# A change to a kernel

A Trainium2 kernel in Tile for eight cores. Each change is traced through the code before it is run; then its result is given, and at the end why.

## The inputs

The reference program's inputs, by name, type and shape, before any split over the cores:

~~~text
x: bfloat16 [8, 512, 32, 32]
L0_conv_norm_w: bfloat16 [512]
L0_conv_norm_b: bfloat16 [512]
L0_conv_qkv_w: bfloat16 [1536, 512]
L0_conv_qkv_b: bfloat16 [1536]
L0_conv_proj_w: bfloat16 [512, 512]
L0_conv_proj_b: bfloat16 [512]
L1_conv_gn_gamma: bfloat16 [512]
L1_conv_gn_beta: bfloat16 [512]
L1_conv_wq: bfloat16 [512, 512]
L1_conv_bq: bfloat16 [512]
L1_conv_wk: bfloat16 [512, 512]
L1_conv_bk: bfloat16 [512]
L1_conv_wv: bfloat16 [512, 512]
L1_conv_bv: bfloat16 [512]
L1_conv_wo: bfloat16 [512, 512]
L1_conv_bo: bfloat16 [512]
~~~

## The kernel

This version passes the check below.

~~~python
import math
from concourse import mybir
from concourse.libnrt import PhysicalAddress, get_dma_mask_from_physical, logical_to_physical_core_id
AF = mybir.ActivationFunctionType
ALU = mybir.AluOpType
BF = mybir.dt.bfloat16
F32 = mybir.dt.float32
AX = mybir.AxisListType
C = 512
N = 1024
CT = 4
NH = 8
HD = 64
MT = N // 128
def input_shard_spec():
    return {"x": (("core_a", "core_b", "hbm"), None, None, None)}
def _select(nc, t, ncol, base, step, mult, op, fill):
    nc.gpsimd.affine_select(
        out=t, in_=t, compare_op=op, fill=fill, base=base, pattern=[[step, ncol]], channel_multiplier=mult
    )
def kernel(tc, ins, outs):
    nc = tc.nc
    out = outs[0]
    x_d = ins["x"][0].rearrange("(t p) h w -> p t (h w)", p=128)
    outv = out.rearrange("b (t p) h w -> b p t (h w)", p=128)
    mm = nc.tensor.matmul
    V, A, G, S = nc.vector, nc.scalar, nc.gpsimd, nc.sync
    keep = tc.sbuf_pool(name="keep", bufs=1)
    psum = tc.psum_pool(name="psum", bufs=1)
    with keep as kp, psum as pp:
        def ring(dt=F32, shape=(128, 2, 512)):
            return pp.tile(list(shape), dt, name="r", tag="r", bufs=3)
        def small():
            return pp.tile([128, 16], F32, name="oS", tag=("oA", "oB")[next(tog) % 2], bufs=1)
        tog = iter(range(100000))
        x = kp.tile([128, CT, N], BF, name="x")
        y = kp.tile([128, CT, N], BF, name="y")
        kk = kp.tile([128, CT, N], BF, name="kk")
        vv = kp.tile([128, MT, C], BF, name="vv")
        yz = kp.tile([128, CT, N], BF, name="yz")
        AT = kp.tile([128, CT, C], BF, name="AT")
        WovT = kp.tile([128, CT, C], BF, name="WovT")
        wpT = kp.tile([128, CT, C], BF, name="wpT")
        vnames = [
            ("L0_conv_norm_w", 4), ("L0_conv_norm_b", 4), ("L0_conv_qkv_b", 12), ("L0_conv_proj_b", 4),
            ("L1_conv_gn_gamma", 4), ("L1_conv_gn_beta", 4), ("L1_conv_bq", 4), ("L1_conv_bv", 4), ("L1_conv_bo", 4),
        ]
        nv = sum(n for _, n in vnames)
        vraw = kp.tile([nv, 128], BF, name="vraw")
        vec = kp.tile([128, nv], BF, name="vec")
        vecf = kp.tile([128, nv], F32, name="vecf")
        ident = kp.tile([128, 128], BF, name="ident")
        grp = kp.tile([128, 128], F32, name="grp")
        ones = kp.tile([128, 128], BF, name="ones")
        onesf = kp.tile([128, 128], F32, name="onesf")
        def sm(name, shape, dt=F32):
            return kp.tile([128] + list(shape), dt, name=name)
        LO, HI = 1e-20, 1e20
        rcs = kp.tile([128, 72], F32, name="rcs")
        flags = kp.tile([1, 8, 8], F32, name="flags")
        anybad = kp.tile([1, 1], mybir.dt.int32, name="anybad")
        offs = {}
        o = 0
        for nm, n in vnames:
            offs[nm] = o
            o += n
        def col(nm, t, n=1, f=True):
            return (vecf if f else vec)[:, offs[nm] + t:offs[nm] + t + n]
        with tc.sbuf_pool(name="l0", bufs=1) as lp, tc.manual_schedule(engines={mybir.EngineType.PE}):
            h = lp.tile([128, CT, N], BF, name="h")
            q = lp.tile([128, CT, N], BF, name="q")
            k = lp.tile([128, CT, N], BF, name="k")
            va = lp.tile([128, MT, NH, HD + 1], BF, name="va")
            wT = lp.tile([128, CT, 3 * C], BF, name="wT")
            wk = lp.tile([128, CT, C], BF, name="wk")
            wq = lp.tile([128, CT, C], BF, name="wq")
            wv = lp.tile([128, CT, C], BF, name="wv")
            woT = lp.tile([128, CT, C], BF, name="woT")
            wqT = lp.tile([128, CT, C], BF, name="wqT")
            wvT = lp.tile([128, CT, C], BF, name="wvT")
            wk_d = ins["L1_conv_wk"].rearrange("(t p) c -> p t c", p=128)
            wq_d = ins["L1_conv_wq"].rearrange("(t p) c -> p t c", p=128)
            for t in range(CT):
                (S, A)[t % 2].dma_start(out=x[:, t, :], in_=x_d[:, t, :])
            for nm, n in vnames:
                G.dma_start(out=vraw[offs[nm]:offs[nm] + n, :], in_=ins[nm].rearrange("(t p) -> t p", p=128))
            S.dma_start(out=wk[:, 0:2, :], in_=wk_d[:, 0:2, :])
            A.dma_start(out=wq[:, 0:2, :], in_=wq_d[:, 0:2, :])
            S.dma_start(out=wk[:, 2:4, :], in_=wk_d[:, 2:4, :])
            A.dma_start(out=wq[:, 2:4, :], in_=wq_d[:, 2:4, :])
            wqkv = ins["L0_conv_qkv_w"]
            for lo, hi in ((0, 2 * C), (2 * C, 3 * C)):
                for t in range(CT):
                    S.dma_start_transpose(out=wT[:, t, lo:hi], in_=wqkv[lo:hi, t * 128:(t + 1) * 128])
            S.dma_start(out=wv[:], in_=ins["L1_conv_wv"].rearrange("(t p) c -> p t c", p=128))
            for nm, dst in (("L1_conv_wo", woT), ("L0_conv_proj_w", wpT), ("L1_conv_wq", wqT), ("L1_conv_wv", wvT)):
                for t in range(CT):
                    S.dma_start_transpose(out=dst[:, t, :], in_=ins[nm][:, t * 128:(t + 1) * 128])
            G.memset(ident[:], 1.0)
            _select(nc, ident[:], 128, 0, -1, 1, ALU.is_equal, 0.0)
            G.memset(grp[:], 1.0 / 16.0)
            for g in range(8):
                sl = grp[:, g * 16:(g + 1) * 16]
                _select(nc, sl, 16, -16 * g, 0, 1, ALU.is_ge, 0.0)
                _select(nc, sl, 16, 16 * g + 15, 0, -1, ALU.is_ge, 0.0)
            G.memset(ones[:], 1.0)
            G.memset(onesf[:], 1.0)
            G.memset(va[:, :, :, HD:HD + 1], 1.0)
            mhalf = kp.tile([128, 8], F32, name="mhalf")
            G.memset(mhalf[:], -0.5)
            st2 = sm("st2", [CT, 2])
            for t in (0, 2, 3):
                bs = lp.tile([128, 2, 6], F32, name="bs", bufs=4)
                for j in range(2):
                    V.bn_stats(bs[:, j, :], x[:, t, j * 512:(j + 1) * 512])
                ag = lp.tile([128, 2], F32, name="ag", bufs=4)
                V.bn_aggr(ag[:], bs[:].rearrange("p a b -> p (a b)"))
                V.tensor_copy(st2[:, t, 0:1], ag[:, 0:1])
                V.scalar_tensor_tensor(st2[:, t, 1:2], ag[:, 0:1], ag[:, 0:1], ag[:, 1:2], ALU.mult, ALU.add)
            jx = lp.tile([128, N], BF, name="jx", bufs=2)
            A.activation(jx[:], x[:, 1, :], AF.Copy, scale=1.0 / N, accum_out=st2[:, 1, 0:1])
            jx = lp.tile([128, N], BF, name="jx", bufs=2)
            A.activation(jx[:], x[:, 1, :], AF.Square, scale=1.0 / math.sqrt(N), accum_out=st2[:, 1, 1:2])
            psa = [ring(), ring()]
            def a_mm(ot):
                for ct in range(CT):
                    mm(psa[ct // 2][:, ct % 2, :], lhsT=wk[:, ot, ct * 128:(ct + 1) * 128], rhs=wq[:, ot, :], start=ot == 0, stop=ot == CT - 1)
            a_mm(0)
            pg = pp.tile([128, 16], F32, name="pg", tag="oB", bufs=1)
            mm(pg[:, 0:8], lhsT=grp[:], rhs=st2[:].rearrange("p a b -> p (a b)"), start=True, stop=True)
            a_mm(1)
            pt = pp.tile([128, nv], BF, name="pt", tag="oA", bufs=1)
            nc.tensor.transpose(pt[:], vraw[:], ident[0:nv, 0:nv])
            a_mm(2)
            a_mm(3)
            gm = sm("gm", [CT, 2])
            V.tensor_copy(gm[:].rearrange("p a b -> p (a b)"), pg[:, 0:8])
            var = sm("var", [CT])
            V.scalar_tensor_tensor(var[:], gm[:, :, 0], -1.0, gm[:, :, 0], ALU.mult, ALU.mult)
            V.tensor_tensor(var[:], gm[:, :, 1], var[:], ALU.add)
            V.tensor_scalar(var[:], var[:], 0.0, 1e-5, ALU.max, ALU.add)
            V.tensor_copy(vecf[:], pt[:])
            V.tensor_copy(vec[:], vecf[:])
            rs = sm("rs", [CT])
            G.tensor_tensor(rs[:], var[:], mhalf[:, 0:CT], ALU.pow)
            sc = sm("sc", [CT])
            sh = sm("sh", [CT])
            V.tensor_tensor(sc[:], rs[:], col("L0_conv_norm_w", 0, 4), ALU.mult)
            V.tensor_tensor(sh[:], gm[:, :, 0], sc[:], ALU.mult)
            V.tensor_tensor(sh[:], col("L0_conv_norm_b", 0, 4), sh[:], ALU.subtract)
            for t in range(CT):
                V.tensor_scalar(h[:, t, :], x[:, t, :], sc[:, t:t + 1], sh[:, t:t + 1], ALU.mult, ALU.add)
            for ct in range(CT):
                A.activation(AT[:, ct, :], psa[ct // 2][:, ct % 2, :], AF.Copy, scale=col("L1_conv_gn_gamma", ct))
            def u_qk(is_k, t, ch):
                def f(ps):
                    base = C if is_k else 0
                    for c in range(CT):
                        mm(ps, lhsT=wT[:, c, base + t * 128:base + (t + 1) * 128], rhs=h[:, c, ch * 512:(ch + 1) * 512], start=c == 0, stop=c == CT - 1)
                    yield
                    if is_k:
                        V.tensor_copy(k[:, t, ch * 512:(ch + 1) * 512], ps)
                    else:
                        V.tensor_scalar(q[:, t, ch * 512:(ch + 1) * 512], ps, col("L0_conv_qkv_b", t), None, ALU.add)
                return f
            def u_v(m):
                def f(ps):
                    for c in range(CT):
                        mm(ps, lhsT=h[:, c, m * 128:(m + 1) * 128], rhs=wT[:, c, 2 * C:3 * C], start=c == 0, stop=c == CT - 1)
                    yield
                    V.tensor_copy(va[:, m, :, 0:HD], ps.rearrange("p (a b) -> p a b", b=HD))
                return f
            def u_wov(ct):
                def f(ps):
                    for ot in range(CT):
                        mm(ps, lhsT=wv[:, ot, ct * 128:(ct + 1) * 128], rhs=woT[:, ot, :], start=ot == 0, stop=ot == CT - 1)
                    yield
                    V.tensor_scalar(WovT[:, ct, :], ps, col("L1_conv_gn_gamma", ct), None, ALU.mult)
                return f
            def run(*units):
                ps = ring()
                gens = [u(ps[:, i, :]) for i, u in enumerate(units)]
                for _ in range(2):
                    for g in gens:
                        next(g, None)
            gb = sm("gb", [CT, 2], BF)
            eq = sm("eq", [CT, 2], BF)
            ev = sm("ev", [CT, 2], BF)
            wu = sm("wu", [CT, 2], BF)
            zz = sm("zz", [CT, 2])
            pbm = sm("pbm", [CT])
            m0 = sm("m0", [1])
            msum = sm("msum", [1])
            def vec_a():
                V.tensor_reduce(msum[:], gm[:, :, 0], AX.X, ALU.add)
                ps = ring()
                mm(ps[:, 0, 0:1], lhsT=onesf[:], rhs=msum[:], start=True, stop=True)
                V.tensor_scalar(m0[:], ps[:, 0, 0:1], 1.0 / C, None, ALU.mult)
                for ct in range(CT):
                    for c in range(CT):
                        mm(ps[:, 1, ct:ct + 1], lhsT=wpT[:, c, ct * 128:(ct + 1) * 128], rhs=col("L0_conv_qkv_b", 8 + c, 1, False), start=(ct == 0 and c == 0), stop=c == CT - 1, skip_group_check=True)
                V.tensor_tensor(pbm[:], ps[:, 1, 0:4], col("L0_conv_proj_b", 0, 4), ALU.add)
                V.tensor_scalar(pbm[:], pbm[:], m0[:], None, ALU.subtract)
            def vec_b():
                V.tensor_copy(gb[:, :, 0], col("L1_conv_gn_gamma", 0, 4, False))
                V.tensor_copy(gb[:, :, 1], col("L1_conv_gn_beta", 0, 4, False))
                ps = ring()
                for i, (dst, wt_, bn) in enumerate(((eq, wqT, "L1_conv_bq"), (ev, wvT, "L1_conv_bv"))):
                    for ot in range(CT):
                        for c in range(CT):
                            mm(ps[:, i, ot * 2:ot * 2 + 2], lhsT=wt_[:, c, ot * 128:(ot + 1) * 128], rhs=gb[:, c, :], start=(c == 0 and ot == 0), stop=c == CT - 1, skip_group_check=True)
                    V.tensor_copy(dst[:, :, 0], ps[:, i, 0:8:2])
                    V.tensor_tensor(dst[:, :, 1], ps[:, i, 1:8:2], col(bn, 0, 4), ALU.add)
            def vec_c():
                ps = ring()
                for i, (wt_, e) in enumerate(((wk, eq), (woT, ev))):
                    for ct in range(CT):
                        for ot in range(CT):
                            mm(ps[:, i, ct * 2:ct * 2 + 2], lhsT=wt_[:, ot, ct * 128:(ct + 1) * 128], rhs=e[:, ot, :], start=(ct == 0 and ot == 0), stop=ot == CT - 1, skip_group_check=True)
                V.tensor_tensor(wu[:], ps[:, 0, 0:8].rearrange("p (a b) -> p a b", b=2), col("L1_conv_gn_gamma", 0, 4).unsqueeze(2).to_broadcast([128, CT, 2]), ALU.mult)
                V.tensor_copy(zz[:].rearrange("p a b -> p (a b)"), ps[:, 1, 0:8])
            on = {}
            oT = {}
            acc = {}
            def qk2(half, p, g):
                pes = []
                ss = [ring(), ring()]
                for i in range(2):
                    m = 2 * g + i
                    for hh in range(2):
                        r = slice(hh * 64, hh * 64 + 64)
                        mm(ss[i][:, hh, :], lhsT=k[r, p, m * 128:(m + 1) * 128], rhs=q[r, p, half * 512:(half + 1) * 512], start=True, stop=True)
                for i in range(2):
                    pe = lp.tile([128, 2, 512], BF, name="pe", bufs=6)
                    A.activation(pe[:], ss[i][:], AF.Exp, scale=1.0 / math.sqrt(HD))
                    pes.append(pe)
                return pes
            def pv2(half, p, g, pes):
                if g == 0:
                    acc[0] = pp.tile([128, 4, HD + 1], F32, name="oA", tag="oA", bufs=1)
                    acc[1] = pp.tile([128, 4, HD + 1], F32, name="oB", tag="oB", bufs=1)
                for i in range(2):
                    m = 2 * g + i
                    for hh in range(2):
                        for nt in range(4):
                            mm(acc[hh][:, nt, :], lhsT=pes[i][:, hh, nt * 128:(nt + 1) * 128], rhs=va[:, m, 2 * p + hh, :],
                               start=(m == 0 and nt == 0), stop=m == MT - 1, skip_group_check=True)
                if g == 3:
                    for hh in range(2):
                        i = ((half * 4 + p) * 2 + hh) * 4
                        rc = rcs[:, i:i + 4]
                        V.reciprocal(rc, acc[hh][:, :, HD])
                        V.tensor_tensor(
                            on[half][:, :, (2 * p + hh) * HD:(2 * p + hh + 1) * HD], acc[hh][:, :, 0:HD],
                            rc.unsqueeze(2).to_broadcast([128, 4, HD]), ALU.mult)
            def otr(half, ps_):
                pt = ring(BF, (128, 2, 1024))
                for i, p in enumerate(ps_):
                    for nt in range(4):
                        nc.tensor.transpose(pt[:, i, nt * 128:(nt + 1) * 128], on[half][:, nt, p * 128:(p + 1) * 128], ident[:])
                for i, p in enumerate(ps_):
                    V.tensor_copy(oT[half][:, p, :], pt[:, i, 0:512])
            ysum = sm("ysum", [8])
            ysq = sm("ysq", [8])
            def u_po(half, t):
                def f(ps):
                    for c in range(CT):
                        mm(ps, lhsT=wpT[:, c, t * 128:(t + 1) * 128], rhs=oT[half][:, c, :], start=c == 0, stop=c == CT - 1)
                    yield
                    sl = slice(half * 512, (half + 1) * 512)
                    i = half * 4 + t
                    V.scalar_tensor_tensor(y[:, t, sl], ps, pbm[:, t:t + 1], x[:, t, sl], ALU.add, ALU.add, accum_out=ysum[:, i:i + 1])
                    jk = lp.tile([128, 512], BF, name="jk", bufs=2)
                    A.activation(jk[:], y[:, t, sl], AF.Square, accum_out=ysq[:, i:i + 1])
                return f
            def u_lk(half, t, act=False):
                def f(ps):
                    sl = slice(half * 512, (half + 1) * 512)
                    for c in range(CT):
                        mm(ps, lhsT=AT[:, c, t * 128:(t + 1) * 128], rhs=y[:, c, sl], start=c == 0, stop=c == CT - 1)
                    yield
                    if act:
                        A.activation(kk[:, t, sl], ps, AF.Copy, scale=col("L1_conv_gn_gamma", t))
                    else:
                        V.tensor_scalar(kk[:, t, sl], ps, col("L1_conv_gn_gamma", t), None, ALU.mult)
                return f
            def u_lv(jt):
                def f(ps):
                    for c in range(CT):
                        mm(ps, lhsT=y[:, c, jt * 128:(jt + 1) * 128], rhs=WovT[:, c, :], start=c == 0, stop=c == CT - 1)
                    yield
                    A.copy(vv[:, jt, :], ps)
                return f
            def U(*units):
                return lambda: run(*units)
            run(u_qk(True, 0, 0), u_qk(False, 0, 0))
            run(u_v(0), u_v(1))
            fill = {
                (0, 0, 0): [U(u_qk(True, 0, 1), u_v(2))],
                (0, 0, 1): [U(u_v(3), u_v(4))],
                (0, 0, 2): [U(u_v(5), u_qk(True, 1, 0))],
                (0, 0, 3): [U(u_v(6), u_v(7)), U(u_qk(False, 1, 0))],
                (0, 1, 0): [U(u_qk(True, 1, 1))],
                (0, 1, 1): [U(u_qk(True, 2, 0))],
                (0, 1, 2): [U(u_qk(False, 2, 0))],
                (0, 1, 3): [U(u_qk(True, 2, 1))],
                (0, 2, 0): [U(u_qk(True, 3, 0))],
                (0, 2, 1): [U(u_qk(False, 3, 0))],
                (0, 2, 2): [U(u_qk(True, 3, 1))],
                (0, 2, 3): [U(u_qk(False, 0, 1))],
                (0, 3, 0): [U(u_wov(0))],
                (0, 3, 1): [vec_a],
                (0, 3, 2): [U(u_wov(1))],
                (0, 3, 3): [U(u_qk(False, 1, 1))],
                (1, 0, 0): [U(u_wov(2))],
                (1, 0, 1): [lambda: otr(0, [0, 1])],
                (1, 0, 2): [lambda: otr(0, [2, 3])],
                (1, 0, 3): [U(u_po(0, 0))],
                (1, 1, 0): [U(u_qk(False, 2, 1))],
                (1, 1, 1): [U(u_po(0, 1))],
                (1, 1, 2): [U(u_po(0, 2))],
                (1, 1, 3): [U(u_qk(False, 3, 1))],
                (1, 2, 0): [U(u_po(0, 3))],
                (1, 2, 1): [U(u_wov(3))],
                (1, 2, 2): [vec_b],
                (1, 2, 3): [U(u_lk(0, 0))],
                (1, 3, 0): [vec_c],
                (1, 3, 1): [lambda: otr(1, [0, 1])],
                (1, 3, 2): [U(u_lk(0, 1))],
            }
            seq = [(hf, p, g) for hf in range(2) for p in range(4) for g in range(4)]
            prev = None
            for hf in range(2):
                on[hf] = lp.tile([128, 4, C], BF, name="on", bufs=2)
                oT[hf] = lp.tile([128, CT, 512], BF, name="oT", bufs=2)
            for st in seq:
                pes = qk2(*st)
                if prev is not None:
                    pv2(*prev[0], prev[1])
                for f in fill.get(st, []):
                    f()
                prev = (st, pes)
            run(u_lk(0, 2), u_lk(0, 3))
            pv2(*prev[0], prev[1])
            run(u_lv(0), u_lv(1))
            otr(1, [2, 3])
            run(u_lv(2), u_lv(3))
            run(u_po(1, 0), u_po(1, 1))
            run(u_po(1, 2), u_po(1, 3))
            run(u_lk(1, 0), u_lk(1, 1, True))
            run(u_lk(1, 2), u_lk(1, 3, True))
            s2 = sm("s2", [2])
            V.tensor_reduce(s2[:, 0:1], ysum[:], AX.X, ALU.add)
            V.tensor_reduce(s2[:, 1:2], ysq[:], AX.X, ALU.add)
            ps = small()
            mm(ps[:, 0:2], lhsT=onesf[:], rhs=s2[:], start=True, stop=True)
            tot = sm("tot", [2])
            V.tensor_scalar(tot[:], ps[:, 0:2], 1.0 / (C * N), None, ALU.mult)
            v1 = sm("v1", [1])
            V.tensor_tensor(v1[:], tot[:, 0:1], tot[:, 0:1], ALU.mult)
            V.tensor_tensor(v1[:], tot[:, 1:2], v1[:], ALU.subtract)
            V.tensor_scalar(v1[:], v1[:], 0.0, 1e-5, ALU.max, ALU.add)
            rstd = sm("rstd", [1])
            G.tensor_tensor(rstd[:], v1[:], mhalf[:, 0:1], ALU.pow)
            rsc = sm("rsc", [1])
            V.tensor_scalar(rsc[:], rstd[:], 1.0 / math.sqrt(C), None, ALU.mult)
            esc = sm("esc", [1])
            V.tensor_tensor(esc[:], rstd[:], rsc[:], ALU.mult)
            nmr = sm("nmr", [1])
            V.tensor_scalar(nmr[:], tot[:, 0:1], rstd[:], -1.0, ALU.mult, ALU.mult)
            ps = small()
            for jt in range(MT):
                for c in range(CT):
                    mm(ps[:, jt * 2:jt * 2 + 2], lhsT=y[:, c, jt * 128:(jt + 1) * 128], rhs=wu[:, c, :], start=(jt == 0 and c == 0), stop=c == CT - 1, skip_group_check=True)
            kd = sm("kd", [16])
            V.tensor_copy(kd[:], ps[:])
            kb = sm("kb", [MT])
            V.scalar_tensor_tensor(kb[:], kd[:, 0:16:2], nmr[:], kd[:, 1:16:2], ALU.mult, ALU.add)
            V.tensor_scalar(kb[:], kb[:], rsc[:], None, ALU.mult)
            zc = sm("zc", [CT])
            V.scalar_tensor_tensor(zc[:], zz[:, :, 0], nmr[:], zz[:, :, 1], ALU.mult, ALU.add)
            V.scalar_tensor_tensor(zc[:], zc[:], m0[:], col("L1_conv_bo", 0, 4), ALU.add, ALU.add)
            for t in range(CT):
                V.tensor_scalar(yz[:, t, :], y[:, t, :], zc[:, t:t + 1], None, ALU.add)
        WS = [256, 256, 256, 256]
        GR = [2, 2, 2, 1]
        P, SP = mybir.EngineType.Pool, mybir.EngineType.SP
        with tc.sbuf_pool(name="l1", bufs=1, reuse_waits="tile") as lp, tc.manual_schedule(engines={mybir.EngineType.PE}):
            pieces = []
            i0 = 0
            for ch, W in enumerate(WS):
                for t0 in range(0, CT, GR[ch]):
                    pieces.append((ch, i0, W, t0, GR[ch]))
                i0 += W
            res = [lp.tile([128, g, W], BF, name=f"res{i}") for i, (ch, i0, W, t0, g) in enumerate(pieces)]
            every = [lp.tile([128, 8, g * W], BF, name=f"every{i}") for i, (ch, i0, W, t0, g) in enumerate(pieces)]
            rank0 = [list(range(8))]
            p1 = {}
            pa = {}
            R = {}
            def qk(ch, gs=(0, 1, 2, 3)):
                W = WS[ch]
                isl = slice(sum(WS[:ch]), sum(WS[:ch]) + W)
                if 0 in gs:
                    p1[ch] = lp.tile([128, MT, W], BF, name="p1", bufs=3)
                    pa[ch] = lp.tile([128, W], F32, name="pa", bufs=3)
                for g in gs:
                    s = ring()
                    for i in range(2):
                        jt = 2 * g + i
                        for c in range(CT):
                            mm(s[:, i, 0:W], lhsT=kk[:, c, jt * 128:(jt + 1) * 128], rhs=y[:, c, isl], start=c == 0, stop=c == CT - 1)
                    for i in range(2):
                        jt = 2 * g + i
                        A.activation(p1[ch][:, jt, :], s[:, i, 0:W], AF.Exp, scale=esc[:], bias=kb[:, jt:jt + 1])
                        if jt == 1:
                            V.tensor_tensor(pa[ch][:], p1[ch][:, 0, :], p1[ch][:, 1, :], ALU.add)
                        elif jt > 1:
                            V.tensor_tensor(pa[ch][:], pa[ch][:], p1[ch][:, jt, :], ALU.add)
            def denom(ch):
                W = WS[ch]
                accb = lp.tile([128, W], BF, name="accb", bufs=2)
                V.tensor_copy(accb[:], pa[ch][:])
                R[ch] = lp.tile([128, W], F32, name="R", bufs=2)
                ps = pp.tile([128, 16], F32, name="oS", tag="oA", bufs=1)
                for it in range(W // 128):
                    mm(ps[:, it:it + 1], lhsT=accb[:, it * 128:(it + 1) * 128], rhs=ones[:, 0:1], start=it == 0, stop=True, skip_group_check=True)
                rc = lp.tile([128, 4], F32, name="rc1", bufs=2)
                ro = 64 + sum(WS[:ch]) // 128
                V.reciprocal(rcs[:, ro:ro + W // 128], ps[:, 0:W // 128])
                V.tensor_scalar(rc[:, 0:W // 128], rcs[:, ro:ro + W // 128], rstd[:], None, ALU.mult)
                dg = lp.tile([128, 4, 128], BF, name="dg", bufs=2)
                for it in range(W // 128):
                    V.tensor_scalar(dg[:, it, :], ident[:], rc[:, it:it + 1], None, ALU.mult)
                return dg
            def bcast(ch, dg):
                W = WS[ch]
                psr = pp.tile([128, 512], F32, name="oR", tag="oB", bufs=1)
                mm(psr[:, 0:W], lhsT=ones[:], rhs=dg[:].rearrange("p a b -> p (a b)")[:, 0:W], start=True, stop=True)
                A.copy(R[ch][:], psr[:, 0:W])
            def pv(ch, ts):
                W = WS[ch]
                i0 = sum(WS[:ch])
                ps = ring()
                for i, t in enumerate(ts):
                    for jt in range(MT):
                        mm(ps[:, i, 0:W], lhsT=vv[:, jt, t * 128:(t + 1) * 128], rhs=p1[ch][:, jt, :], start=jt == 0, stop=jt == MT - 1)
                return ps
            def fin(ch, ps, ts):
                W = WS[ch]
                i0 = sum(WS[:ch])
                for i, t in enumerate(ts):
                    tm = lp.tile([128, W], BF, name="tm", bufs=4)
                    V.tensor_tensor(tm[:], ps[:, i, 0:W], R[ch][:], ALU.mult)
                    j = next(n for n, pc in enumerate(pieces) if pc[0] == ch and pc[3] <= t < pc[3] + pc[4])
                    V.tensor_tensor(res[j][:, t - pieces[j][3], :], tm[:], yz[:, t, i0:i0 + W], ALU.add)
            with tc.collective(replica_groups=rank0, shared_outs=[e[:] for e in every] + [flags[:]], sems=len(pieces) + 1) as cc:
                def send(j):
                    ch, i0, W, t0, g = pieces[j]
                    for arm in tc.SwitchCoreId([P, SP], n=128):
                        rank = arm.logical % 8
                        if rank:
                            dst = PhysicalAddress.from_phys(logical_to_physical_core_id(arm.logical - rank, arm.node_id_4, trn_type="TRN2"))
                            mask = get_dma_mask_from_physical(arm.pa.phys, dst.phys)
                            engs = [e for e in range(16) if mask >> e & 1][-8:]
                            cc.remote_dma(every[j][:, rank, :], res[j][:].rearrange("p a b -> p (a b)"), remote_sem=cc.sems[j], pid=dst.pnc, routing_id=dst.rid, dma_engine_mask=sum(1 << e for e in engs))
                        else:
                            if j == 0:
                                cc.wait_entry_barrier(synchronizes=[e[:] for e in every])
                            S.dma_start(out=outv[0][:, t0:t0 + g, i0:i0 + W], in_=res[j][:])
                            cc.wait_inc(cc.sems[j], 56, acquire=[every[j][:]])
                            for t in range(g):
                                S.dma_start(
                                    out=outs[0][1:8].rearrange("b (t p) h w -> p b t (h w)", p=128)[:, :, t0 + t, i0:i0 + W],
                                    in_=every[j][:, 1:8, t * W:(t + 1) * W])
                def emit(ch, halves=(0, 1)):
                    if 0 in halves:
                        dg = denom(ch)
                    for hv in halves:
                        ts = [2 * hv, 2 * hv + 1]
                        ps = pv(ch, ts)
                        if hv == 0:
                            bcast(ch, dg)
                        fin(ch, ps, ts)
                        for j, pc in enumerate(pieces):
                            if pc[0] == ch and pc[3] in ts:
                                send(j)
                qk(0)
                run(u_lv(4), u_lv(5))
                run(u_lv(6), u_lv(7))
                emit(0)
                qk(1)
                qk(2, (0, 1))
                emit(1)
                qk(2, (2, 3))
                qk(3, (0, 1))
                emit(2, (0,))
                qk(3, (2, 3))
                emit(2, (1,))
                emit(3)
                ck = lp.tile([128, 72], F32, name="ck")
                V.tensor_scalar(ck[:], rcs[:], LO, HI, ALU.max, ALU.min)
                V.tensor_tensor(ck[:], ck[:], rcs[:], ALU.is_equal)
                good = lp.tile([128, 1], F32, name="good")
                V.tensor_reduce(good[:], ck[:], AX.X, ALU.min)
                ps = pp.tile([128, 16], F32, name="oS", tag="oA", bufs=1)
                mm(ps[0:1, 0:1], lhsT=good[:], rhs=onesf[:, 0:1], start=True, stop=True)
                bad = lp.tile([1, 8], F32, name="bad")
                V.tensor_scalar(bad[:], ps[0:1, 0:1].to_broadcast([1, 8]), 127.5, None, ALU.is_lt)
                cc.remote_dma_broadcast_einops(flags[:], bad[:], remote_sem=cc.sems[len(pieces)], repeat="R p f -> S p R f")
                cc.wait_inc(cc.sems[len(pieces)], 16, acquire=[flags[:]])
                fsum = lp.tile([1, 1], F32, name="fsum")
                V.tensor_reduce(fsum[:], flags[:].rearrange("p a b -> p (a b)"), AX.X, ALU.add)
                V.tensor_copy(anybad[:], fsum[:])
        with tc.If(nc.values_load(anybad[0:1, 0:1], min_val=0, max_val=64) > 0):
            with tc.sbuf_pool(name="sp", bufs=1) as lp:
                def load_t(src):
                    raw = lp.tile([128, CT, C], BF, name="raw", bufs=2)
                    S.dma_start(out=raw[:], in_=src.rearrange("(t p) c -> p t c", p=128))
                    w = lp.tile([128, CT, C], BF, name="w", bufs=2)
                    for t in range(CT):
                        ps = ring(BF, (128, 2, 1024))
                        for ot in range(CT):
                            nc.tensor.transpose(ps[:, 0, ot * 128:(ot + 1) * 128], raw[:, ot, t * 128:(t + 1) * 128], ident[:])
                        V.tensor_copy(w[:, t, :], ps[:, 0, 0:512])
                    return w
                def linear(w, src, evac):
                    for t in range(CT):
                        for ch in range(2):
                            ps = ring()
                            for c in range(CT):
                                mm(ps[:, 0, :], lhsT=w[:, c, t * 128:(t + 1) * 128], rhs=src[:, c, ch * 512:(ch + 1) * 512], start=c == 0, stop=c == CT - 1)
                            evac(t, slice(ch * 512, (ch + 1) * 512), ps[:, 0, :])
                def values(w, src, dst):
                    for m in range(MT):
                        ps = ring()
                        for c in range(CT):
                            mm(ps[:, 0, :], lhsT=src[:, c, m * 128:(m + 1) * 128], rhs=w[:, c, :], start=c == 0, stop=c == CT - 1)
                        V.tensor_copy(dst[:, m, :], ps[:, 0, :])
                def probs(terms, scale):
                    s = ring()
                    for ch in range(2):
                        for i, (l, r) in enumerate(terms):
                            mm(s[:, ch, :], lhsT=l, rhs=r[:, ch * 512:(ch + 1) * 512], start=i == 0, stop=i == len(terms) - 1)
                    mx = lp.tile([128, 1], F32, name="mx", bufs=2)
                    V.tensor_reduce(mx[:], s[:].rearrange("p a b -> p (a b)"), AX.X, ALU.max)
                    V.tensor_scalar(mx[:], mx[:], -scale, None, ALU.mult)
                    P_ = lp.tile([128, N], BF, name="P", bufs=2)
                    sm_ = lp.tile([128, 1], F32, name="sm_", bufs=2)
                    A.activation(P_[:], s[:].rearrange("p a b -> p (a b)"), AF.Exp, bias=mx[:], scale=scale, accum_out=sm_[:])
                    V.reciprocal(sm_[:], sm_[:])
                    V.tensor_scalar(P_[:], P_[:], sm_[:], None, ALU.mult)
                    ps = ring(BF, (128, 2, 1024))
                    for m in range(MT):
                        nc.tensor.transpose(ps[:, 0, m * 128:(m + 1) * 128], P_[:, m * 128:(m + 1) * 128], ident[:])
                    PT = lp.tile([128, MT, 128], BF, name="PT", bufs=2)
                    V.tensor_copy(PT[:].rearrange("p a b -> p (a b)"), ps[:, 0, :])
                    return PT
                qs = lp.tile([128, CT, N], BF, name="qs")
                ks = lp.tile([128, CT, N], BF, name="ks")
                hs = lp.tile([128, CT, N], BF, name="hs")
                vs = lp.tile([128, MT, C], BF, name="vs")
                ons = lp.tile([128, MT, C], BF, name="ons")
                os_ = lp.tile([128, CT, N], BF, name="os_")
                for t in range(CT):
                    V.tensor_scalar(hs[:, t, :], x[:, t, :], sc[:, t:t + 1], sh[:, t:t + 1], ALU.mult, ALU.add)
                wqkv = ins["L0_conv_qkv_w"]
                linear(load_t(wqkv[0:C, :]), hs, lambda t, sl, ps: V.tensor_scalar(qs[:, t, sl], ps, col("L0_conv_qkv_b", t), None, ALU.add))
                linear(load_t(wqkv[C:2 * C, :]), hs, lambda t, sl, ps: V.tensor_copy(ks[:, t, sl], ps))
                values(load_t(wqkv[2 * C:3 * C, :]), hs, vs)
                for hd in range(NH):
                    r = slice(hd % 2 * HD, hd % 2 * HD + HD)
                    for nt in range(MT):
                        PT = probs([(qs[r, hd // 2, nt * 128:(nt + 1) * 128], ks[r, hd // 2, :])], 1.0 / math.sqrt(HD))
                        ps = ring()
                        for m in range(MT):
                            mm(ps[:, 0, 0:HD], lhsT=PT[:, m, :], rhs=vs[:, m, hd * HD:(hd + 1) * HD], start=m == 0, stop=m == MT - 1)
                        V.tensor_copy(ons[:, nt, hd * HD:(hd + 1) * HD], ps[:, 0, 0:HD])
                for t in range(CT):
                    ps = ring(BF, (128, 2, 1024))
                    for nt in range(MT):
                        nc.tensor.transpose(ps[:, 0, nt * 128:(nt + 1) * 128], ons[:, nt, t * 128:(t + 1) * 128], ident[:])
                    V.tensor_copy(os_[:, t, :], ps[:, 0, :])
                s8 = lp.tile([128, 2, 8], F32, name="s8")
                def evac_y(t, sl, ps):
                    i = t * 2 + sl.start // 512
                    V.scalar_tensor_tensor(y[:, t, sl], ps, pbm[:, t:t + 1], x[:, t, sl], ALU.add, ALU.add, accum_out=s8[:, 0, i:i + 1])
                    jk = lp.tile([128, 512], BF, name="jk", bufs=2)
                    A.activation(jk[:], y[:, t, sl], AF.Square, accum_out=s8[:, 1, i:i + 1])
                linear(load_t(ins["L0_conv_proj_w"]), os_, evac_y)
                s2 = lp.tile([128, 2], F32, name="s2")
                V.tensor_reduce(s2[:], s8[:], AX.X, ALU.add)
                ps = ring()
                mm(ps[:, 0, 0:2], lhsT=onesf[:], rhs=s2[:], start=True, stop=True)
                tot = lp.tile([128, 2], F32, name="tot")
                V.tensor_scalar(tot[:], ps[:, 0, 0:2], 1.0 / (C * N), None, ALU.mult)
                v1 = lp.tile([128, 1], F32, name="v1")
                V.tensor_tensor(v1[:], tot[:, 0:1], tot[:, 0:1], ALU.mult)
                V.tensor_tensor(v1[:], tot[:, 1:2], v1[:], ALU.subtract)
                V.tensor_scalar(v1[:], v1[:], 0.0, 1e-5, ALU.max, ALU.add)
                G.tensor_tensor(v1[:], v1[:], mhalf[:, 0:1], ALU.pow)
                s1 = lp.tile([128, 2, CT], F32, name="s1")
                V.tensor_scalar(s1[:, 0, :], col("L1_conv_gn_gamma", 0, 4), v1[:], None, ALU.mult)
                V.tensor_scalar(s1[:, 1, :], s1[:, 0, :], tot[:, 0:1], None, ALU.mult)
                V.tensor_tensor(s1[:, 1, :], col("L1_conv_gn_beta", 0, 4), s1[:, 1, :], ALU.subtract)
                for t in range(CT):
                    V.tensor_scalar(hs[:, t, :], y[:, t, :], s1[:, 0, t:t + 1], s1[:, 1, t:t + 1], ALU.mult, ALU.add)
                linear(load_t(ins["L1_conv_wq"]), hs, lambda t, sl, ps: V.tensor_scalar(qs[:, t, sl], ps, col("L1_conv_bq", t), None, ALU.add))
                linear(load_t(ins["L1_conv_wk"]), hs, lambda t, sl, ps: V.tensor_copy(ks[:, t, sl], ps))
                values(load_t(ins["L1_conv_wv"]), hs, vs)
                for nt in range(MT):
                    sl = slice(nt * 128, (nt + 1) * 128)
                    PT = probs([(qs[:, c, sl], ks[:, c, :]) for c in range(CT)], 1.0 / math.sqrt(C))
                    for t in range(CT):
                        ps = ring()
                        for m in range(MT):
                            mm(ps[:, 0, 0:128], lhsT=vs[:, m, t * 128:(t + 1) * 128], rhs=PT[:, m, :], start=m == 0, stop=m == MT - 1)
                        V.tensor_scalar(os_[:, t, sl], ps[:, 0, 0:128], col("L1_conv_bv", t), None, ALU.add)
                rb = lp.tile([128, CT], F32, name="rb")
                V.tensor_scalar(rb[:], col("L1_conv_bo", 0, 4), m0[:], None, ALU.add)
                linear(load_t(ins["L1_conv_wo"]), os_, lambda t, sl, ps: V.scalar_tensor_tensor(hs[:, t, sl], ps, rb[:, t:t + 1], y[:, t, sl], ALU.add, ALU.add))
                for i in range(4):
                    mine = lp.tile([128, CT, 256], BF, name="mine", bufs=1)
                    V.tensor_copy(mine[:], hs[:, :, i * 256:(i + 1) * 256])
                    ev = lp.tile([128, 8, CT * 256], BF, name="ev", bufs=1)
                    with tc.collective(replica_groups=rank0, shared_outs=[ev[:]], sems=1) as c2:
                        c2.remote_dma_broadcast_einops(ev[:], mine[:].rearrange("p a b -> p (a b)"), remote_sem=c2.sems[0], repeat="R p f -> S p R f")
                        c2.wait_inc(c2.sems[0], 16, acquire=[ev[:]])
                    for b in range(8):
                        S.dma_start(out=outv[b][:, :, i * 256:(i + 1) * 256], in_=ev[:, b].rearrange("p (t w) -> p t w", t=CT))
~~~

## The check

Each version is built for the chip and then run in the instruction-level simulator with its race detector on. The run must end, and the outputs must be finite and agree with the reference within bounds. A version can fail by a data race, a semaphore race, a deadlock, NaN or inf, wrong values, a read of memory that it has not written, or a refusal by the build. The simulator fills memory that was never written with NaN and refuses most reads of bytes that still belong to an earlier tile. Tile gives a tile its slot at its first write; tiles of one tag take their slots in the order in which the code first writes them, while other ready work may be reordered; a deadlock over slots is found when the kernel is built.

## Change 1, to the kernel above

~~~diff
--- before.py
+++ after.py
@@ -1,5 +1,6 @@
 import math
 from concourse import mybir
+from concourse import bass
 from concourse.libnrt import PhysicalAddress, get_dma_mask_from_physical, logical_to_physical_core_id
 AF = mybir.ActivationFunctionType
 ALU = mybir.AluOpType
@@ -121,6 +122,11 @@
             A.activation(jx[:], x[:, 1, :], AF.Copy, scale=1.0 / N, accum_out=st2[:, 1, 0:1])
             jx = lp.tile([128, N], BF, name="jx", bufs=2)
             A.activation(jx[:], x[:, 1, :], AF.Square, scale=1.0 / math.sqrt(N), accum_out=st2[:, 1, 1:2])
+            wz = lp.tile([128, 512], BF, name="wz")
+            V.memset(wz[:], 0.0)
+            wps = pp.tile([128, 512], F32, name="wps", tag="oA", bufs=1)
+            for _ in range(12):
+                mm(wps[:], lhsT=wz[:, 0:128], rhs=wz[:], start=True, stop=True)
             psa = [ring(), ring()]
             def a_mm(ot):
                 for ct in range(CT):
@@ -152,23 +158,31 @@
                 V.tensor_scalar(h[:, t, :], x[:, t, :], sc[:, t:t + 1], sh[:, t:t + 1], ALU.mult, ALU.add)
             for ct in range(CT):
                 A.activation(AT[:, ct, :], psa[ct // 2][:, ct % 2, :], AF.Copy, scale=col("L1_conv_gn_gamma", ct))
-            def u_qk(is_k, t, ch):
+            def u_qk(is_k, t, ch, act=False):
                 def f(ps):
                     base = C if is_k else 0
                     for c in range(CT):
                         mm(ps, lhsT=wT[:, c, base + t * 128:base + (t + 1) * 128], rhs=h[:, c, ch * 512:(ch + 1) * 512], start=c == 0, stop=c == CT - 1)
                     yield
-                    if is_k:
-                        V.tensor_copy(k[:, t, ch * 512:(ch + 1) * 512], ps)
+                    sl = slice(ch * 512, (ch + 1) * 512)
+                    if is_k and act:
+                        A.copy(k[:, t, sl], ps)
+                    elif is_k:
+                        V.tensor_copy(k[:, t, sl], ps)
+                    elif act:
+                        A.activation(q[:, t, sl], ps, AF.Identity, bias=col("L0_conv_qkv_b", t))
                     else:
-                        V.tensor_scalar(q[:, t, ch * 512:(ch + 1) * 512], ps, col("L0_conv_qkv_b", t), None, ALU.add)
+                        V.tensor_scalar(q[:, t, sl], ps, col("L0_conv_qkv_b", t), None, ALU.add)
                 return f
-            def u_v(m):
+            def u_v(m, act=False):
                 def f(ps):
                     for c in range(CT):
                         mm(ps, lhsT=h[:, c, m * 128:(m + 1) * 128], rhs=wT[:, c, 2 * C:3 * C], start=c == 0, stop=c == CT - 1)
                     yield
-                    V.tensor_copy(va[:, m, :, 0:HD], ps.rearrange("p (a b) -> p a b", b=HD))
+                    if act:
+                        A.copy(va[:, m, :, 0:HD], ps.rearrange("p (a b) -> p a b", b=HD))
+                    else:
+                        V.tensor_copy(va[:, m, :, 0:HD], ps.rearrange("p (a b) -> p a b", b=HD))
                 return f
             def u_wov(ct):
                 def f(ps):
@@ -284,23 +298,31 @@
                     else:
                         V.tensor_scalar(kk[:, t, sl], ps, col("L1_conv_gn_gamma", t), None, ALU.mult)
                 return f
-            def u_lv(jt):
+            def u_lv(jt, act=False):
                 def f(ps):
                     for c in range(CT):
                         mm(ps, lhsT=y[:, c, jt * 128:(jt + 1) * 128], rhs=WovT[:, c, :], start=c == 0, stop=c == CT - 1)
                     yield
-                    A.copy(vv[:, jt, :], ps)
+                    if act:
+                        A.copy(vv[:, jt, :], ps)
+                    else:
+                        V.tensor_copy(vv[:, jt, :], ps)
                 return f
+            def run1(u, tag):
+                g = u(pp.tile([128, 512], F32, name="o1", tag=tag, bufs=1)[:])
+                next(g, None)
+                next(g, None)
             def U(*units):
                 return lambda: run(*units)
-            run(u_qk(True, 0, 0), u_qk(False, 0, 0))
-            run(u_v(0), u_v(1))
+            run(u_qk(True, 0, 0), u_qk(False, 0, 0, True))
+            run1(u_v(0), "oA")
+            run1(u_v(1), "oB")
             fill = {
-                (0, 0, 0): [U(u_qk(True, 0, 1), u_v(2))],
-                (0, 0, 1): [U(u_v(3), u_v(4))],
-                (0, 0, 2): [U(u_v(5), u_qk(True, 1, 0))],
-                (0, 0, 3): [U(u_v(6), u_v(7)), U(u_qk(False, 1, 0))],
-                (0, 1, 0): [U(u_qk(True, 1, 1))],
+                (0, 0, 0): [U(u_qk(True, 0, 1, True), u_v(2))],
+                (0, 0, 1): [U(u_v(3, True), u_v(4))],
+                (0, 0, 2): [U(u_v(5), u_qk(False, 1, 0, True))],
+                (0, 0, 3): [U(u_qk(True, 1, 0, True), u_v(6))],
+                (0, 1, 0): [U(u_v(7), u_qk(True, 1, 1, True))],
                 (0, 1, 1): [U(u_qk(True, 2, 0))],
                 (0, 1, 2): [U(u_qk(False, 2, 0))],
                 (0, 1, 3): [U(u_qk(True, 2, 1))],
@@ -308,25 +330,25 @@
                 (0, 2, 1): [U(u_qk(False, 3, 0))],
                 (0, 2, 2): [U(u_qk(True, 3, 1))],
                 (0, 2, 3): [U(u_qk(False, 0, 1))],
-                (0, 3, 0): [U(u_wov(0))],
-                (0, 3, 1): [vec_a],
+                (0, 3, 0): [U(u_wov(0)), vec_a],
+                (0, 3, 1): [U(u_qk(False, 1, 1))],
                 (0, 3, 2): [U(u_wov(1))],
-                (0, 3, 3): [U(u_qk(False, 1, 1))],
-                (1, 0, 0): [U(u_wov(2))],
-                (1, 0, 1): [lambda: otr(0, [0, 1])],
-                (1, 0, 2): [lambda: otr(0, [2, 3])],
-                (1, 0, 3): [U(u_po(0, 0))],
-                (1, 1, 0): [U(u_qk(False, 2, 1))],
-                (1, 1, 1): [U(u_po(0, 1))],
-                (1, 1, 2): [U(u_po(0, 2))],
-                (1, 1, 3): [U(u_qk(False, 3, 1))],
-                (1, 2, 0): [U(u_po(0, 3))],
-                (1, 2, 1): [U(u_wov(3))],
-                (1, 2, 2): [vec_b],
-                (1, 2, 3): [U(u_lk(0, 0))],
-                (1, 3, 0): [vec_c],
+                (0, 3, 3): [U(u_wov(2))],
+                (1, 0, 0): [U(u_qk(False, 2, 1))],
+                (1, 0, 1): [lambda: otr(0, [0, 1]), lambda: otr(0, [2, 3])],
+                (1, 0, 2): [U(u_po(0, 0))],
+                (1, 0, 3): [U(u_po(0, 1))],
+                (1, 1, 0): [U(u_po(0, 2))],
+                (1, 1, 1): [U(u_po(0, 3))],
+                (1, 1, 2): [U(u_qk(False, 3, 1))],
+                (1, 1, 3): [U(u_wov(3))],
+                (1, 2, 0): [U(u_lk(0, 0))],
+                (1, 2, 1): [U(u_lk(0, 1))],
+                (1, 2, 2): [U(u_lk(0, 2)), vec_b],
+                (1, 2, 3): [U(u_lk(0, 3))],
+                (1, 3, 0): [U(u_lv(0)), vec_c],
                 (1, 3, 1): [lambda: otr(1, [0, 1])],
-                (1, 3, 2): [U(u_lk(0, 1))],
+                (1, 3, 2): [lambda: otr(1, [2])],
             }
             seq = [(hf, p, g) for hf in range(2) for p in range(4) for g in range(4)]
             prev = None
@@ -340,11 +362,10 @@
                 for f in fill.get(st, []):
                     f()
                 prev = (st, pes)
-            run(u_lk(0, 2), u_lk(0, 3))
+            run(u_lv(1, True))
             pv2(*prev[0], prev[1])
-            run(u_lv(0), u_lv(1))
-            otr(1, [2, 3])
-            run(u_lv(2), u_lv(3))
+            run(u_lv(2, True), u_lv(3, True))
+            otr(1, [3])
             run(u_po(1, 0), u_po(1, 1))
             run(u_po(1, 2), u_po(1, 3))
             run(u_lk(1, 0), u_lk(1, 1, True))
@@ -486,8 +507,8 @@
                             if pc[0] == ch and pc[3] in ts:
                                 send(j)
                 qk(0)
-                run(u_lv(4), u_lv(5))
-                run(u_lv(6), u_lv(7))
+                run(u_lv(4, True), u_lv(5))
+                run(u_lv(6, True), u_lv(7))
                 emit(0)
                 qk(1)
                 qk(2, (0, 1))
@@ -495,7 +516,8 @@
                 qk(2, (2, 3))
                 qk(3, (0, 1))
                 emit(2, (0,))
-                qk(3, (2, 3))
+                qk(3, (2,))
+                qk(3, (3,))
                 emit(2, (1,))
                 emit(3)
                 ck = lp.tile([128, 72], F32, name="ck")
@@ -568,14 +590,18 @@
                 linear(load_t(wqkv[0:C, :]), hs, lambda t, sl, ps: V.tensor_scalar(qs[:, t, sl], ps, col("L0_conv_qkv_b", t), None, ALU.add))
                 linear(load_t(wqkv[C:2 * C, :]), hs, lambda t, sl, ps: V.tensor_copy(ks[:, t, sl], ps))
                 values(load_t(wqkv[2 * C:3 * C, :]), hs, vs)
-                for hd in range(NH):
-                    r = slice(hd % 2 * HD, hd % 2 * HD + HD)
+                qh = lp.tile([HD, NH, N], BF, name="qh")
+                kh = lp.tile([HD, NH, N], BF, name="kh")
+                for src, dst in ((qs, qh), (ks, kh)):
+                    for hh in range(2):
+                        S.dma_start(out=dst[:, hh:NH:2, :], in_=src[hh * HD:(hh + 1) * HD, :, :])
+                with tc.For_i(0, NH, 1) as hd:
                     for nt in range(MT):
-                        PT = probs([(qs[r, hd // 2, nt * 128:(nt + 1) * 128], ks[r, hd // 2, :])], 1.0 / math.sqrt(HD))
+                        PT = probs([(qh[:, bass.ds(hd, 1), nt * 128:(nt + 1) * 128].rearrange("p a n -> p (a n)"), kh[:, bass.ds(hd, 1), :].rearrange("p a n -> p (a n)"))], 1.0 / math.sqrt(HD))
                         ps = ring()
                         for m in range(MT):
-                            mm(ps[:, 0, 0:HD], lhsT=PT[:, m, :], rhs=vs[:, m, hd * HD:(hd + 1) * HD], start=m == 0, stop=m == MT - 1)
-                        V.tensor_copy(ons[:, nt, hd * HD:(hd + 1) * HD], ps[:, 0, 0:HD])
+                            mm(ps[:, 0, 0:HD], lhsT=PT[:, m, :], rhs=vs[:, m, bass.ds(hd * HD, HD)], start=m == 0, stop=m == MT - 1)
+                        V.tensor_copy(ons[:, nt, bass.ds(hd * HD, HD)], ps[:, 0, 0:HD])
                 for t in range(CT):
                     ps = ring(BF, (128, 2, 1024))
                     for nt in range(MT):
@@ -608,8 +634,8 @@
                 linear(load_t(ins["L1_conv_wq"]), hs, lambda t, sl, ps: V.tensor_scalar(qs[:, t, sl], ps, col("L1_conv_bq", t), None, ALU.add))
                 linear(load_t(ins["L1_conv_wk"]), hs, lambda t, sl, ps: V.tensor_copy(ks[:, t, sl], ps))
                 values(load_t(ins["L1_conv_wv"]), hs, vs)
-                for nt in range(MT):
-                    sl = slice(nt * 128, (nt + 1) * 128)
+                with tc.For_i(0, MT, 1) as nt:
+                    sl = bass.ds(nt * 128, 128)
                     PT = probs([(qs[:, c, sl], ks[:, c, :]) for c in range(CT)], 1.0 / math.sqrt(C))
                     for t in range(CT):
                         ps = ring()
~~~

### Trace

1. The hunks in order.
 - `bass` is imported.
 - `wz` (SBUF, 1 KiB per partition) and `wps` (PSUM, tag "oA") are added, with twelve matmuls.
 - `u_qk` and `u_v` gain an `act` flag that moves the evacuation to `A`.
 - `u_lv` evacuates on `V` unless `act` is set.
 - `run1` takes a one-bank PSUM tile under "oA" or "oB".
 - The `fill` table is reordered.
 - The tail after the loop gets `run(u_lv(1, True))`, a later pair of `u_lv`, and `otr(1, [3])`.
 - In the second layer, evacuations of `u_lv(4)` to `u_lv(7)` are split over two engines, and `qk(3, (2, 3))` becomes two calls.
 - The fallback branch gets `qh`, `kh`, four DMAs and two `For_i` loops with `bass.ds`.

2. `wps` is [128, 512] F32, so 2048 bytes, exactly one bank. Tag "oA" previously held tiles padded to a bank. The ring has 3 buffers of 2 banks, so 6, plus "oA" and "oB" makes 8 of 8. Each warm-up matmul has `start=True` and reads `wz`, which `V.memset(wz[:], 0.0)` writes in full. Does `pt`, the next "oA" tile, wait on something that never comes? `wps` has no reader, so its last access is the twelfth matmul, issued earlier on the same PE queue. No cycle arises.

3. `run1(u_v(0), "oA")` follows `pt`, which `V.tensor_copy(vecf[:], pt[:])` drains. `run1(u_v(1), "oB")` follows `pg`, which the copy to `gm` drains. `acc[0]` and `acc[1]` are first written in `pv2(0, 0, 0, ...)`, after the two V copies into `va`. Those copies depend only on matmuls issued earlier, so the slots are freed.

4. New operands on ScalarE: `A.activation(q[...], ps, AF.Identity, bias=col(...))` reads PSUM, writes bf16 SBUF and takes a [128, 1] F32 bias from `vecf`. ScalarE may read PSUM, and the Trainium skill's ScalarE page gives scale and bias as immediates or per-partition pointers. `vecf` is written before `sc` is formed. `A.copy(va[:, m, :, 0:HD], ...)` has matching [128, 8, 64] shapes.

5. The loop body fixes the consumption order: `pes = qk2(*st)`, then `pv2(*prev[0], prev[1])`, then `for f in fill.get(st, [])`. Thus a fill at step n is traced after the `pv2` for step n-1. Key availability for `qk2` is checked first.
 - (0,0,0) and (0,0,1) need k(0,0) and q(0,0), both made before the loop.
 - (0,0,2) needs k(0,1), from fill (0,0,0).
 - (0,1,0) needs q(1,0) and k(1,0), from fills (0,0,2) and (0,0,3).
 - (0,1,2) needs k(1,1), from fill (0,1,0).
 Each producer precedes its reader.

6. Value tiles are checked the same way; `pv2` for group g reads `va[:, m, 2 * p + hh, :]` with m = 2g and 2g+1.
 - Step (0,0,1) runs g=0: m=0, 1 come from the two `run1` calls.
 - Step (0,0,2) runs g=1: m=2 comes from fill (0,0,0), m=3 from fill (0,0,1).
 - Step (0,0,3) runs g=2: m=4 comes from fill (0,0,1), m=5 from fill (0,0,2).
 - Step (0,1,0) runs g=3: m=6 comes from fill (0,0,3). Which fill made m=7?

7. The old entry at (0,0,3) held `U(u_v(6), u_v(7))`. The new one is `U(u_qk(True, 1, 0, True), u_v(6))`, and `u_v(7)` now stands in `(0, 1, 0): [U(u_v(7), u_qk(True, 1, 1, True))]`. At st=(0,1,0) the code calls `qk2(0,1,0)`, then `pv2(0, 0, 3, pes)`, and only then that fill. Could another line have written the bytes? The only other write to `va` is `G.memset(va[:, :, :, HD:HD + 1], 1.0)`, which fills column 64 of each head alone. Columns 0 to 63 of `va[:, 7, 0, :]` and `va[:, 7, 1, :]` have no earlier writer.

8. Can scheduling repair the order? PE runs under `tc.manual_schedule`, so its instructions stay as written: the m=7 matmuls of `pv2(0,0,3)` come before the matmuls of `u_v(7)`. The later copy into `va[:, 7]` is a write after that read, which Tile tracks as a write-after-read dependency, so it is held behind the read. Tile traces dependencies in program order and cannot create a value that is traced later. The slot of `va` exists from the memset, so there is no slot deadlock; `va` comes from the first `l0` pool, beneath which no earlier tile lay, so the bytes are virgin memory filled with NaN.

9. The consequence is certain on all eight cores. With m=7 and hh=0, nt=0, the matmul contracts 128 rows of `va[:, 7, 0, :]`, of which 64 columns were never written. If the run were allowed on, `acc[0]` and `acc[1]` would hold NaN in those columns and `on[0]` heads 0 and 1 would too.

10. The remaining fill entries.
 - q(1,1) at (0,3,1) serves (1,1,0); q(2,1) at (1,0,0) serves (1,2,0); q(3,1) at (1,1,2) serves (1,3,0).
 - `on[0]` is complete after `pv2(0,3,3)` in step (1,0,0), before both `otr(0, ...)` at (1,0,1). `pbm` comes from `vec_a` at (0,3,0), before the first `u_po` at (1,0,2).
 - `u_po(0,3)` at (1,1,1) completes half 0 of `y` before `u_lk(0,0)` at (1,2,0). `WovT` is complete at (1,1,3), before `u_lv(0)`.
 - `otr(1, [2])` at (1,3,2) follows `pv2(1,2,3)` in step (1,3,0).
 These orders hold.

11. The fallback: `qh` and `kh` take 16 KiB each. The DMA `dst[:, hh:NH:2, :]` from `src[hh * HD:(hh + 1) * HD, :, :]` is [64, 4, 1024] on both sides, and head 2p+hh maps to pair p. Rough sums give about 122 KiB for the pool and 55 KiB kept, under the usable 208 KiB. How the builder treats tiles allocated inside `For_i` is not shown in these lines, and no finding is drawn from it.

12. The earliest fault, and one certain on every schedule, is the read of `va[:, 7, 0:2, 0:64]` in `pv2(0,0,3)` ahead of `u_v(7)`. It is forecast to show as a read of never-written memory; NaN in an output is its downstream form. No earlier hunk yields a fault.

Verdict before the run: it reads memory that it has not written, or goes out of bounds (chance of passing: 3 in 100).

### Result

The version read memory that it had not written, or went out of bounds.

~~~text
concourse.bass_interp.WorkerFailure: Worker process crashed during simulation: 1 (exit code 1), 2 (exit code 1), 3 (exit code 1), 4 (exit code 1), 5 (exit code 1), 6 (exit code 1), 7 (exit code 1), 8 (exit code 1)
Worker 1 raised RuntimeError: Attempt to read data for sbuf tensor va_126 (id: 27) accessed memory that's partially uninitialized
(The other workers' errors are in this exception's `raised`, and on stderr.)
~~~

## Trying a fix

Step 7 of the trace found it. The message's sbuf tensor `va_126` is `va`; "partially uninitialized" fits block m=7, where `pv2(0, 0, 3)` reads columns 0 to 63 while only column 64 is set. `u_v(7)` must be traced before step (0,1,0), so fill (0,0,3) takes it.

~~~diff
--- before.py
+++ after.py
@@ -322,6 +322,6 @@
                 (0, 0, 1): [U(u_v(3, True), u_v(4))],
                 (0, 0, 2): [U(u_v(5), u_qk(False, 1, 0, True))],
-                (0, 0, 3): [U(u_qk(True, 1, 0, True), u_v(6))],
-                (0, 1, 0): [U(u_v(7), u_qk(True, 1, 1, True))],
+                (0, 0, 3): [U(u_qk(True, 1, 0, True), u_v(6)), U(u_v(7))],
+                (0, 1, 0): [U(u_qk(True, 1, 1, True))],
                 (0, 1, 1): [U(u_qk(True, 2, 0))],
                 (0, 1, 2): [U(u_qk(False, 2, 0))],
~~~

All eight value blocks are now traced before `pv2(0, 0, 3)`, and k(1,1) is still ready for step (0,1,2). One more ring tile is taken in step (0,0,3), where the original also made two runs, and its evacuation depends only on earlier PE work, so no cycle arises. PSUM stays at 8 banks. The build accepted the loops and SBUF sizes; a value or race fault hidden behind the early stop is the remaining risk. Chance of passing: 89 in 100.

The patched version passed the check.

The run confirms that with `U(u_v(7))` at (0, 0, 3) the check passes, so no further fault shows there; the patched version was not run on a chip. The patch cures the fault. It gives up the shared ring tile of `u_v(7)` and `u_qk(True, 1, 1, True)` and takes one ring tile more. Whether the run entered the fallback's `For_i` loops is not shown, so they are not proven.

## Why change 1 failed

The rule comes from the code and the check: PE keeps written order under `tc.manual_schedule`, and a plain matmul's read, like that of `va` in `pv2`, may not precede every write of its bytes. Before the change, `U(u_v(6), u_v(7))` at (0, 0, 3) kept it. By the code a chip would also be harmed (not run): the matmuls would use leftover SBUF bytes, and the layer-0 denominators, taken from the ones column, would not reveal it.

The trace in hindsight. The forecast was right. Step 7 decided it, with step 8 closing the hope of reordering. Two side remarks are inexact. Step 7's "The only other write to `va`" is wrong for the whole tile: `u_v(0)` to `u_v(6)` write it too, at m = 0 to 6; the statement holds for `va[:, 7]`. Step 11's "about 122 KiB" is about 2 KiB low: the fallback pool's tiles sum to about 124 KiB, which with the 55 KiB kept is still below 208 KiB. Step 11 left the tiles inside `For_i` open. The patched version keeps those loops, so the build accepts them; whether the simulator entered that branch is not printed.

To carry over. When a software-pipelined fill table is reshuffled, list for each consumer step which earlier fill writes each tile index it reads; here the fill at a step comes after the `pv2` of the step before, so the value tiles that `pv2(0, 0, g)` reads must be filled by the fills of step (0, 0, g) at the latest, although that `pv2` runs in the next step.
